# Two conditional feed-forward layers with shared and top-six routed experts

A Trainium2 kernel in raw Bass, and a series of changes to it. Each change is traced through the code, then its result is given.

Four groups of 512 tokens pass through the first layer, the conditional projection and the router; the tensor engine ranks each choice within its expert, and the vector engine prepares the slots and the (token, weight) pairs for a slot table. A ones-matrix matmul then counts the choices per expert, and the vector engine turns the counts into flags that say whether an expert needs its third tile of 128 rows. A second loop over the groups computes the shared expert, and a loop over 64 experts gathers rows by indirect DMA, transposes them, multiplies gate, up and down weights, and scatter-adds the weighted rows into three DRAM accumulators. Every engine has its own program, and explicit semaphores order all SBUF buffers, PSUM banks and DMAs; the flags choose between 256- and 384-row branches.

## The inputs

The reference program's inputs, by name, type and shape:

~~~text
x: float32 [64, 32, 256]
itok_B_0_7: int32 [64]
fside_8xS_0: float32 [8, 32]
itok_B_0_15: int32 [64]
L0_cond_weights: float32 [8, 32, 32]
L0_ffn_U: float32 [8, 256, 64]
L0_ffn_V: float32 [8, 64, 256]
L0_ffn_W1: float32 [256, 256]
L0_ffn_b1: float32 [256]
L0_ffn_W2: float32 [256, 8]
L0_ffn_b2: float32 [8]
L1_cond_W: float32 [16, 256, 256]
L1_cond_b: float32 [16, 256]
L1_ffn_gate_w: float32 [64, 256]
L1_ffn_w_gate: float32 [64, 176, 256]
L1_ffn_w_up: float32 [64, 176, 256]
L1_ffn_w_down: float32 [64, 256, 176]
L1_ffn_sh_gate: float32 [352, 256]
L1_ffn_sh_up: float32 [352, 256]
L1_ffn_sh_down: float32 [256, 352]
~~~

## The kernel

This version passes the check below. Parts that the changes do not touch are left out, as marked.

~~~python
from contextlib import ExitStack
import concourse.bass as bass
from concourse import mybir
F32 = mybir.dt.float32
BF16 = mybir.dt.bfloat16
I32 = mybir.dt.int32
U32 = mybir.dt.uint32
ALU = mybir.AluOpType
ACT = mybir.ActivationFunctionType
AX = mybir.AxisListType
P = 128
B, S, D = 64, 32, 256
N = B * S
NS0, NS1 = 8, 16
K0, R0 = 8, 64
E, TOPK, F, FS = 64, 6, 176, 352
CAP = 2 * ((N * TOPK + E - 1) // E)
DC = D // P
G = 4
GT = N // G
TG = GT // P
TT = N // P
BG = B // G
BT = P // S
KR = K0 * R0
KC = KR // P
TJ = CAP // P
LROWS = P * E * TJ
FR, FT = P, F - P
CU = 64
WROW = DC * (FR + CU + FT + FR) + D
SCH = [(0, P), (P, P), (2 * P, FS - 2 * P)]
NW = 8
UE = 4
assert TJ * P == CAP and G * GT == N and BG % NW == 0
def program(nc, x, xT, idq0, idb0, idb1, w0, fs0, W1, b1, W2, b2, VT, UT, cW, cb, gT, wblk, wdt, sgu, sd, out):
    ctx = ExitStack()
    with ctx:
        def sb(name, shape, dt=F32):
            return ctx.enter_context(nc.sbuf_tensor(name, shape, dt))
        def sem(name):
            return ctx.enter_context(nc.semaphore(name))
        rows = nc.dram_tensor("token_rows", [N + P, D], F32).ap()
        table = nc.dram_tensor("slot_table", [LROWS, 2], I32).ap()
        acc = [nc.dram_tensor(f"acc{j}", [N + P, D], F32).ap() for j in range(TJ)]
# ... lines 46 to 110 left out
        OH = sb("OH", [P, TOPK, TG * E])
        M = sb("M", [P, TG * E], BF16)
# ... lines 113 to 141 left out
        bank = [ctx.enter_context(nc.psum_tensor(f"bank{i}", [P, 512], F32)) for i in range(8)]
        bankb = bank[1][:, :].bitcast(BF16)
        def gcol(b, k, lo, n):
            o = k * (FR + CU + FT + FR) + lo
            return wb[:, b, o:o + n]
        def g_first(b, k): return gcol(b, k, 0, FR)
        def rest(b, k): return gcol(b, k, FR, CU + FT)
        def u_first(b, k): return gcol(b, k, FR + CU + FT, FR)
        def down_first(b): return wb[:, b, WROW - D:WROW]
        s_tick = sem("tick")
        s_const = sem("consts_made")
# ... lines 153 to 228 left out
        PV = 28
        @block.sync
        def _(sp):
# ... lines 232 to 247 left out
            def cond_weights(n, slot):
                which = sp.value_load(i_b1[0:1, bass.ds(n, 1)], min_val=0, max_val=NS1 - 1)
                sp.dma_start(cw_s[:, slot, :, :], cW[bass.ds(which, 1), :, :].rearrange("a (k p) n -> p (a k) n", p=P))\
                  .then_inc(s_cw[slot], 16)
# ... lines 252 to 260 left out
            def group(g, last):
                if not last:
                    sp.wait_ge(s_mix, 2 * g + 2)
                    sp.sem_inc(s_tick, 1)
                    sp.dma_start(x_g[:, :, :], x[bass.ds((g + 1) * GT, GT), :].rearrange("(t p) d -> p t d", p=P)).then_inc(s_x, 16)
                    sp.wait_ge(s_x1, 2 * g + 2)
                    sp.sem_inc(s_tick, 1)
                    sp.dma_start(xT_g[:, :, :], xT[:, bass.ds((g + 1) * GT, GT)].rearrange("(k p) n -> p k n", p=P)).then_inc(s_xT, 16)
                for m in range(BG - NW if last else BG):
                    sp.wait_ge(s_cwf, g * BG + m + 1)
# ... lines 271 to 273 left out
                sp.sem_inc(s_tick, 1)
                sp.dma_start(rows[bass.ds(g * GT, GT), :].rearrange("(t p) d -> p t d", p=P), ctok[:, :, :]).then_inc(s_rows, 16)
            with sp.Fori(0, G - 1) as g:
                group(g, False)
            group(G - 1, True)
            def weights(e, b):
                sp.dma_start(wb[:, b, :], wblk[bass.ds(e, 1), :, :].rearrange("a p n -> p (a n)")).then_inc(s_wb[b], 16)
                sp.dma_start(wt[:, b, :], wdt[bass.ds(e, 1), :, :].rearrange("a p n -> p (a n)")).then_inc(s_wb[b], 16)
            weights(0, 0)
            weights(1, 1)
            sp.wait_ge(s_scat, 16 * TOPK * TT)
            sp.dma_start(lst[:, :, :].rearrange("p n c -> p (n c)"), table.rearrange("(p n) c -> p (n c)", p=P)).then_inc(s_lst, 16)
            with sp.Fori(0, E // 2 - 1) as i:
                for b in range(2):
                    sp.wait_ge(s_dp, 2 * (2 * i + b + 1))
                    sp.sem_inc(s_tick, 1)
                    weights(2 * i + b + 2, b)
            for q in range(G):
                if q == 0:
                    for j in range(2):
                        sp.wait_ge(s_acc[j], ACC0 + 16 * E)
                    sp.wait_ge(s_land, E + 2)
                if q >= 2:
                    sp.wait_ge(s_fin, q - 1)
# ... lines 298 to 306 left out
        def _(pool):
# ... lines 308 to 328 left out
            pool.affine_select(out=selv, in_=selv, compare_op=ALU.is_ge, fill=0.0, base=0,
                               pattern=[[-3, K0], [0, R0]], channel_multiplier=1)
            pool.iota(linit[:, :, 0], [[0, E * TJ]], base=N, channel_multiplier=1).then_inc(s_const, 1)
            pool.wait_ge(s_const, 3)
            pool.affine_select(out=selv, in_=selv, compare_op=ALU.is_ge, fill=0.0, base=2,
                               pattern=[[3, K0], [0, R0]], channel_multiplier=-1)
            pool.tensor_copy(identb[:, :], ident[:, :]).then_inc(s_const, 1)
            for j in range(TJ):
                pool.dma_start(acc[j].rearrange("(p r) d -> p r d", p=P),
                               zrow[:, :].unsqueeze(1).to_broadcast([P, (N + P) // P, D])).then_inc(s_acc[j], 16)
            pool.wait_ge(s_init, 32)
            with pool.Fori(0, G) as g:
# ... lines 341 to 348 left out
                pool.sem_inc(s_pf, 1)
            def flag(field, e):
                return pool.value_load(flags[0:1, field, bass.ds(e, 1)], min_val=0, max_val=16 * (E + 1) + 32 * E)
            def gathers(e, u):
                pool.tensor_copy(ids[:, u % UE, :], lst[:, bass.ds(e * TJ, TJ), 0]).then_inc(s_ids2, 1)
                pool.tensor_copy(wcol[:, u % UE, :], lst[:, bass.ds(e * TJ, TJ), 1].bitcast(F32)).then_inc(s_ids2, 1)
                used = flag(0, e)
                pool.wait_ge(s_ids2, 2 * e + 2)
                pool.sem_inc(s_tick, 1)
                def gather(j):
                    pool.indirect_dma_start(xg[:, u % UE, j, :], None, rows,
                                            bass.IndirectOffsetOnAxis(ids[:, u % UE, j:j + 1], 0)).then_inc(s_xg[u % UE], 16)
                gather(0)
                gather(1)
                with pool.If(used > 0):
                    gather(2)
            def scatters(e, u):
                used = flag(0, e)
                landed2 = flag(1, e)
                def scatter(j):
                    pool.indirect_dma_start(acc[j], bass.IndirectOffsetOnAxis(ids[:, u % UE, j:j + 1], 0),
                                            yo[:, u % 2, j, :], None, compute_op=ALU.add).then_inc(s_acc[j], 16)
                for j in range(2):
                    pool.wait_ge(s_acc[j], ACC0 + 16 * e)
                pool.wait_ge(s_acc[2], landed2)
                pool.sem_inc(s_land, 1)
                pool.wait_ge(s_ys, e + 2)
                pool.sem_inc(s_tick, 1)
                scatter(0)
                pool.wait_ge(s_yv, e + 2)
                pool.sem_inc(s_tick, 1)
                scatter(1)
                with pool.If(used > 0):
                    scatter(2)
            pool.wait_ge(s_flags, 1)
            pool.wait_ge(s_lst, 16)
            pool.wait_ge(s_rows, 16 * G)
            gathers(0, 0)
            gathers(1, 1)
            def experts(e0, last):
                for u in range(UE):
                    e = e0 + u
                    if not (last and u >= UE - 2):
                        pool.wait_ge(s_xp, 2 * e + 2)
                        pool.sem_inc(s_tick, 1)
                        gathers(e + 2, u + 2)
                    scatters(e, u)
            with pool.Fori(0, E // UE - 1) as i:
                experts(i * UE, False)
            experts(E - UE, True)
            for j in range(2):
                pool.wait_ge(s_acc[j], ACC0 + 16 * E)
            pool.wait_ge(s_acc[2], pool.value_load(last_wait[0:1, 0:1], min_val=1, max_val=16 * (E + 1)))
            pool.sem_inc(s_land, 1)
        @block.scalar
        def _(act):
            act.sem_inc(s_ys, 1)
            act.wait_ge(s_cbp, 1)
            act.activation(cbT[:, :, :].rearrange("p k b -> p (k b)"), bank[7][:, 0:DC * B], ACT.Copy).then_inc(s_cbT, 1)
            with act.Fori(0, G) as g:
                act.wait_ge(s_mix, 2 * g + 1)
                act.activation(h0T[:, 0, :], bank[0][:, :], ACT.Copy).then_inc(s_h0, 1)
                for c in range(DC):
                    act.wait_ge(s_hp, 2 * g + 1 + c)
# ... lines 413 to 415 left out
                act.wait_ge(s_aTp, g + 1)
                act.activation(alT[:, :], bankb[0:3 * K0, 0:GT], ACT.Copy).then_inc(s_aT, 1)
                for c in range(KC):
                    act.wait_ge(s_sp, KC * g + c + 1)
                    if c >= 2:
                        act.wait_ge(s_z, KC * g + c - 1)
                    act.activation(spread[:, c % 2, :], bank[2 + c % 2][:, :], ACT.Copy).then_inc(s_spr, 1)
                for h in range(2):
                    act.wait_ge(s_x1p, 2 * g + h + 1)
                    act.activation(base[:, bass.ds(g * TG + 2 * h, 2), :],
                                   bank[4 + h][:, :].rearrange("p (t d) -> p t d", d=D), ACT.Copy).then_inc(s_base, 1)
                act.wait_ge(s_c, 2 * g + 2)
                act.activation(cT_all[:, :, bass.ds(g * GT, GT)], cT[:, :, :], ACT.Copy).then_inc(s_call, 1)
                for h in range(2):
                    act.wait_ge(s_ctp, 2 * g + h + 1)
                    act.activation(ctok[:, 2 * h:2 * h + 2, :].rearrange("p t d -> p (t d)"), bank[h][:, :], ACT.Copy).then_inc(s_ct, 1)
                act.wait_ge(s_m8, g + 1)
                act.activation(Lm[:, :, :], Lm[:, :, :], ACT.Exp).then_inc(s_m8e, 1)
                act.activation(v8m[:, :, :], v8m[:, :, :], ACT.Exp).then_inc(s_m8e, 1)
                act.wait_ge(s_rows, 16 * g + 16)
            with act.Fori(0, G) as g:
                for c, (lo, n) in enumerate(SCH):
                    act.wait_ge(s_sh, len(SCH) * g + c + 1)
                    act.activation(sil[0:n, c, :], bank[2 * c][0:n, :], ACT.Silu).then_inc(s_sil, 1)
            def by_size(used, work):
                act.sem_inc(s_tick, 1)
                with act.If(used > 0):
                    work(CAP)
                with act.Else():
                    work(2 * P)
            def flag(e):
                return act.value_load(flags[0:1, 0, bass.ds(e, 1)], min_val=0, max_val=1)
            def tokens(e, u):
                used = flag(e)
                act.wait_ge(s_xp, 2 * e + 1)
                by_size(used, lambda n: act.activation(xgT[:, u % 2, 0, 0:n], bank[0][:, 0:n], ACT.Copy).then_inc(s_xs, 1))
            def expert(e, u, last):
                def silus(n):
                    act.activation(sg[:, 0, 0:n], bank[2][:, 0:n], ACT.Silu).then_inc(s_sg, 1)
                    act.wait_ge(s_gu, 3 * e + 3)
                    act.activation(sg[0:FT, 1, 0:n], bank[4][0:FT, 0:n], ACT.Silu).then_inc(s_sg, 1)
                used = flag(e)
                act.wait_ge(s_gu, 3 * e + 1)
                by_size(used, silus)
                if not last:
                    tokens(e + 1, u + 1)
                act.wait_ge(s_ids2, 2 * e + 2)
                act.wait_ge(s_land, e + 1)
                act.wait_ge(s_dp, 2 * e + 1)
                act.activation(yo[:, u % 2, 0, :], bank[5][:, 0:D], ACT.Copy, scale=wcol[:, u % UE, 0:1]).then_inc(s_ys, 1)
            act.wait_ge(s_flags, 1)
            tokens(0, 0)
            with act.Fori(0, E // UE - 1) as i:
                for u in range(UE):
                    expert(i * UE + u, u, False)
            for u in range(UE):
                expert(E - UE + u, u, u == UE - 1)
        @block.vector
        def _(dve):
            v = nc.vector
            done = [0, 0]
            def link(ins, g=0):
                done[1] += 1
                ins.then_inc(s_v, 1)
                dve.wait_ge(s_v, g * PV + (done[0] + done[1]))
            dve.sem_inc(s_yv, 1)
            v.memset(mc[:, :, :], 0.0)
            v.memset(gath0[:, :, :], 0.0)
            v.memset(bd[:, :, :], 0.0)
            dve.wait_ge(s_const, 1)
            v.tensor_copy(iota64[:, :], iota_i[:, :])
            v.tensor_copy(e_off[:, :], e_off_i[:, :])
            link(v.tensor_copy(pcol[:, :], pcol_i[:, :]))
            dve.wait_ge(s_ids, 48)
            v.tensor_copy(f_q0[:, :], i_q0[:, :])
            v.tensor_copy(f_b0[:, :], i_b0[:, :])
            link(v.tensor_copy(f_b1[:, :], i_b1[:, :]))
            v.tensor_scalar(oh1[:, :], f_b1[:, :], pcol[0:NS1, 0:1], None, ALU.is_equal).then_inc(s_dve0, 1)
            link(v.tensor_scalar(f_b0[:, :], f_b0[:, :], pcol[0:NS0, 0:1], None, ALU.is_equal))
            dve.wait_ge(s_wall, 16 * (BT + 1))
            v.tensor_tensor(bias0[:, :, :], f_b0[:, :].unsqueeze(2).to_broadcast([NS0, B, S]),
                            fs_s[:, :].unsqueeze(1).to_broadcast([NS0, B, S]), ALU.mult)
            for n in range(NS0):
                last = v.tensor_scalar(maskq[:, n, :], f_q0[:, :], float(n), None, ALU.is_equal)
            link(last)
            for n in range(NS0):
# ... lines 502 to 506 left out
            done[0], done[1] = done[1], 0
            with dve.Fori(0, G) as g:
                done[1] = 0
                dve.wait_ge(s_mix, 2 * g + 2)
# ... lines 511 to 536 left out
                for c in range(DC):
                    v.tensor_tensor(cT[:, c, :].rearrange("p (b s) -> p b s", s=S),
                                    bank[6 + c][:, :].rearrange("p (b s) -> p b s", s=S),
                                    cbT[:, c, bass.ds(g * BG, BG)].unsqueeze(2).to_broadcast([P, BG, S]), ALU.add).then_inc(s_c, 1)
                dve.wait_ge(s_rp, g + 1)
                link(v.tensor_copy(Ls[:, :, :].rearrange("p t e -> p (t e)"), bank[2][:, 0:TG * E]), g)
# ... lines 543 to 558 left out
                with nc.allow_low_precision(reason="counts up to 16 are exact"):
                    link(v.reduce_sum(M[:, :], OH[:, :, :].rearrange("p k n -> p n k"), AX.X), g)
                    for t in range(TG):
                        last = v.tensor_tensor(mc[:, t + 1, :], mc[:, t, :], M[:, t * E:(t + 1) * E], ALU.add)
                        if t < TG - 1:
                            link(last, g)
# ... lines 565 to 569 left out
                link(v.reduce_sum(s6[:, :], v8m[:, :, 0:TOPK], AX.X), g)
                link(v.tensor_scalar(s6[:, :], s6[:, :], 1e-20, None, ALU.add), g)
                link(v.reciprocal(s6[:, :], s6[:, :]), g)
                dve.wait_ge(s_pf, g + 1)
                v.tensor_tensor(pair[:, :, :, 1].bitcast(F32), v8m[:, :, 0:TOPK],
                                s6[:, :].unsqueeze(2).to_broadcast([P, TG, TOPK]), ALU.mult)
                v.tensor_copy(pair[:, :, :, 0], tokid[:, bass.ds(g * TG, TG)].unsqueeze(2).to_broadcast([P, TG, TOPK]))
                dve.wait_ge(s_rk, g + 1)
                v.tensor_scalar(sa[:, :], bank[3][:, 0:TG * E], float(P), float(1 - LROWS), ALU.is_ge, ALU.mult)
                v.tensor_scalar(sbb[:, :], bank[3][:, 0:TG * E], float(2 * P), float(1 - LROWS), ALU.is_ge, ALU.mult)
                v.scalar_tensor_tensor(sc[:, :].rearrange("p (t e) -> p t e", e=E), bank[3][:, 0:TG * E].rearrange("p (t e) -> p t e", e=E),
                                       float(E * TJ), e_off[:, :].unsqueeze(1).to_broadcast([P, TG, E]), ALU.mult, ALU.add).then_inc(s_rkr, 1)
                dve.wait_ge(s_rkr, g + 1)
                link(v.tensor_tensor(sa[:, :], sa[:, :], sbb[:, :], ALU.add), g)
                link(v.tensor_tensor(sc[:, :], sc[:, :], sa[:, :], ALU.add), g)
                link(v.tensor_tensor(OH[:, :, :], OH[:, :, :], sc[:, :].unsqueeze(1).to_broadcast([P, TOPK, TG * E]), ALU.mult), g)
                link(v.reduce_sum(slf[:, :, :], OH[:, :, :].rearrange("p k (t e) -> p k t e", e=E), AX.X), g)
                v.tensor_copy(sli[:, :, :], slf[:, :, :]).then_inc(s_pair, 1)
                assert done[1] == PV, done
            steps = [0]
            def flink(ins):
                steps[0] += 1
                ins.then_inc(s_fl, 1)
                dve.wait_ge(s_fl, steps[0])
            dve.wait_ge(s_cnt, 1)
            flink(v.tensor_scalar(third[:, :], bank[7][:, 0:E], float(2 * P) + 0.5, None, ALU.is_ge))
            flink(v.tensor_tensor_scan(seen[:, :], ones16[:, :], third[:, :], 0.0, ALU.mult, ALU.add))
            v.tensor_copy(flags[:, 0, :], third[:, :])
            flink(v.tensor_tensor(fl[:, :], seen[:, :], third[:, :], ALU.subtract))
            flink(v.tensor_scalar(flags[:, 1, :], fl[:, :], 16.0, float(ACC0), ALU.mult, ALU.add))
            flink(v.tensor_scalar(fl[:, :], seen[:, :], 16.0, float(ACC0), ALU.mult, ALU.add))
            v.tensor_copy(last_wait[:, :], fl[:, E - 1:E])
            for u in range(UE):
                last = v.tensor_tensor_scan(seen[:, u:E:UE], ones16[:, 0:E:UE], third[:, u:E:UE], 0.0, ALU.mult, ALU.add)
            flink(last)
            v.tensor_copy(fl[:, :], xw_i[:, :]).then_inc(s_fl, 1)
            steps[0] += 1
            dve.wait_ge(s_fl, steps[0])
            flink(v.scalar_tensor_tensor(fl[:, :], seen[:, :], 16.0, fl[:, :], ALU.mult, ALU.add))
            v.tensor_copy(flags[:, 2, :], fl[:, :]).then_inc(s_flags, 1)
            dve.wait_ge(s_base, 2 * G)
            with dve.Fori(0, G) as g:
                for c, (lo, n) in enumerate(SCH):
                    dve.wait_ge(s_sil, len(SCH) * g + c + 1)
                    v.tensor_tensor(hs[0:n, c, :], sil[0:n, c, :], bank[2 * c + 1][0:n, :], ALU.mult).then_inc(s_hs, 1)
                for h in range(2):
                    dve.wait_ge(s_sdp, 2 * g + h + 1)
                    rows2 = base[:, bass.ds(g * TG + 2 * h, 2), :]
                    v.tensor_tensor(rows2, rows2, bank[6 + h][:, :].rearrange("p (t d) -> p t d", d=D), ALU.add).then_inc(s_sb, 1)
            def by_size(used, work):
                dve.sem_inc(s_tick, 1)
                with dve.If(used > 0):
                    work(CAP)
                with dve.Else():
                    work(2 * P)
            def flag(e):
                return dve.value_load(flags[0:1, 0, bass.ds(e, 1)], min_val=0, max_val=1)
            def tokens(e, u):
                used = flag(e)
                dve.wait_ge(s_xp, 2 * e + 2)
                by_size(used, lambda n: v.tensor_copy(xgT[:, u % 2, 1, 0:n], bank[1][:, 0:n]).then_inc(s_xv, 1))
            def expert(e, u, last):
                def hidden(n):
                    v.tensor_tensor(hh[:, u % 2, 0, 0:n], sg[:, 0, 0:n], bank[3][:, 0:n], ALU.mult).then_inc(s_hh, 1)
                    dve.wait_ge(s_sg, 2 * e + 2)
                    v.tensor_tensor(hh[0:FT, u % 2, 1, 0:n], sg[0:FT, 1, 0:n], bank[4][CU:CU + FT, 0:n], ALU.mult).then_inc(s_hh, 1)
                used = flag(e)
                dve.wait_ge(s_sg, 2 * e + 1)
                dve.wait_ge(s_gu, 3 * e + 2)
                by_size(used, hidden)
                if not last:
                    tokens(e + 1, u + 1)
                used = flag(e)
                dve.wait_ge(s_ids2, 2 * e + 2)
                dve.wait_ge(s_land, e + 1)
                dve.wait_ge(s_dp, 2 * e + 1)
                def rows_out(j):
                    return v.tensor_scalar(yo[:, u % 2, j, :], bank[5 + j][:, 0:D], wcol[:, u % UE, j:j + 1], None, ALU.mult)
                dve.sem_inc(s_tick, 1)
                with dve.If(used > 0):
                    rows_out(2)
                dve.wait_ge(s_dp, 2 * e + 2)
                rows_out(1).then_inc(s_yv, 1)
            tokens(0, 0)
            with dve.Fori(0, E // UE - 1) as i:
                for u in range(UE):
                    expert(i * UE + u, u, False)
            for u in range(UE):
                expert(E - UE + u, u, u == UE - 1)
            for q in range(G):
                dve.wait_ge(s_yin[q % 2], 16 * TJ * (q // 2 + 1))
                part = base[:, q * TG:(q + 1) * TG, :]
                for j in range(TJ):
                    last = v.tensor_tensor(part, part, yin[q % 2][:, j, :, :], ALU.add)
                    if j < TJ - 1:
                        last.then_inc(s_cv, 1)
                        dve.wait_ge(s_cv, q * (TJ - 1) + j + 1)
                last.then_inc(s_fin, 1)
        @block.tensor
        def _(pe):
            mm, tr = nc.tensor.matmul, nc.tensor.transpose
            pe.wait_ge(s_w, 16 * 8)
            pe.wait_ge(s_dve0, 2)
            pe.wait_ge(s_const, 4)
            for c in range(DC):
                last = mm(bank[7][:, c * B:(c + 1) * B], cbs[:, c * P:(c + 1) * P], oh1[:, :], start=True, stop=True)
            last.then_inc(s_cbp, 1)
            pe.wait_ge(s_cbT, 1)
            with pe.Fori(0, G) as g:
                pe.wait_ge(s_x, 16 * g + 16)
                for c in range(DC):
                    for t in range(TG):
                        o = bank[c][:, t * P:(t + 1) * P]
                        mm(o, x_g[:, t, c * P:(c + 1) * P], bd[:, bass.ds(g * TG + t, 1), :].rearrange("p a n -> p (a n)"),
                           start=True, stop=False)
                        last = mm(o, ones8[:, :], bias0[:, bass.ds((g * TG + t) * BT, BT), :].rearrange("p b s -> p (b s)"),
# ... lines 686 to 692 left out
                def vx(o):
                    for c in range(DC):
                        last = mm(bank[4 + o][:, :], VTs[:, c, o * P:(o + 1) * P], h0T[:, c, :], start=c == 0, stop=c == DC - 1)
                    last.then_inc(s_vx, 1)
# ... lines 697 to 710 left out
                for c in range(KC):
                    if c >= 2:
                        pe.wait_ge(s_spr, KC * g + c - 1)
                    mm(bank[2 + c % 2][:, :], sel[:, c * P:(c + 1) * P], alT[:, :], start=True, stop=True).then_inc(s_sp, 1)
                pe.wait_ge(s_z, KC * g + KC)
                for o in range(DC):
                    for c in range(KC):
                        last = mm(bank[o][:, :], UTs[:, c, o * P:(o + 1) * P], z[:, c, :], start=c == 0, stop=c == KC - 1)
                    last.then_inc(s_up, 1)
                pe.wait_ge(s_x1, 2 * g + 2)
                for t in range(TG):
                    for c in range(DC):
                        last = tr(bank[4 + t // 2][:, (t % 2) * D + c * P:(t % 2) * D + (c + 1) * P], x1T[:, c, t * P:(t + 1) * P], ident[:, :])
                    if t % 2:
                        last.then_inc(s_x1p, 1)
                for m in range(BG):
                    pe.wait_ge(s_cw[m % NW], 16 * (BG // NW * g + m // NW + 1))
                    for o in range(DC):
                        for c in range(DC):
                            last = mm(bank[6 + o][:, m * S:(m + 1) * S], cw_s[:, m % NW, c, o * P:(o + 1) * P],
                                      x1T[:, c, m * S:(m + 1) * S], start=c == 0, stop=c == DC - 1)
                    last.then_inc(s_cwf, 1)
                pe.wait_ge(s_c, 2 * g + 2)
                for t in range(TG):
                    for c in range(DC):
                        last = mm(bank[2][:, t * E:(t + 1) * E], cT[:, c, t * P:(t + 1) * P], gTs[:, c, :], start=c == 0, stop=c == DC - 1)
                last.then_inc(s_rp, 1)
                for t in range(TG):
                    for c in range(DC):
                        last = tr(bank[t // 2][:, (t % 2) * D + c * P:(t % 2) * D + (c + 1) * P], cT[:, c, t * P:(t + 1) * P], ident[:, :])
                    if t % 2:
                        last.then_inc(s_ctp, 1)
                pe.wait_ge(s_M, g + 1)
                for t in range(TG):
                    mm(bank[3][:, t * E:(t + 1) * E], tri[:, :], M[:, t * E:(t + 1) * E], start=True, stop=False)
                    last = mm(bank[3][:, t * E:(t + 1) * E], onesb[:, :], mc[:, t, :], start=False, stop=True)
                last.then_inc(s_rk, 1)
                pe.wait_ge(s_ct, 2 * g + 2)
                pe.wait_ge(s_rkr, g + 1)
            mm(bank[7][:, 0:E], onesb[:, :], mc[:, TG, :], start=True, stop=True).then_inc(s_cnt, 1)
            pe.wait_ge(s_ws, 16 * (1 + len(SCH)))
            pe.wait_ge(s_call, G)
            with pe.Fori(0, G) as g:
                for s_, (lo, n) in enumerate(SCH):
                    for a in range(2):
                        for c in range(DC):
                            last = mm(bank[2 * s_ + a][0:n, :], sgus[:, c, a, lo:lo + n], cT_all[:, c, bass.ds(g * GT, GT)],
                                      start=c == 0, stop=c == DC - 1)
                    last.then_inc(s_sh, 1)
                pe.wait_ge(s_hs, len(SCH) * (g + 1))
                for t in range(TG):
                    for s_, (lo, n) in enumerate(SCH):
                        last = mm(bank[6 + t // 2][:, (t % 2) * D:(t % 2 + 1) * D], hs[0:n, s_, t * P:(t + 1) * P], sds[0:n, s_, :],
                                  start=s_ == 0, stop=s_ == len(SCH) - 1)
                    if t % 2:
                        last.then_inc(s_sdp, 1)
                pe.wait_ge(s_sb, 2 * g + 2)
            def flag(field, e):
                return pe.value_load(flags[0:1, field, bass.ds(e, 1)], min_val=0, max_val=16 * (E + 1) + 32 * E)
            def by_size(used, work):
                with pe.If(used > 0):
                    work(TJ)
                with pe.Else():
                    work(2)
            def tokens(e, u):
                def work(tiles):
                    for c in range(DC):
                        for j in range(tiles):
                            last = tr(bank[c][:, j * P:(j + 1) * P], xg[:, u % UE, j, c * P:(c + 1) * P], ident[:, :])
                        last.then_inc(s_xp, 1)
                used = flag(0, e)
                pe.wait_ge(s_xg[u % UE], flag(2, e))
                by_size(used, work)
            def expert(e, n2, u, last):
                b = u % 2
                def gate_up(tiles):
                    n = tiles * P
                    for o, w, m in ((2, g_first, FR), (3, u_first, FR), (4, rest, CU + FT)):
                        for c in range(DC):
                            ins = mm(bank[o][0:m, 0:n], w(b, c), xgT[:, b, c, 0:n], start=c == 0, stop=c == DC - 1)
                        ins.then_inc(s_gu, 1)
                def down(j):
                    o = bank[5 + j][:, 0:D]
                    mm(o, hh[:, b, 0, j * P:(j + 1) * P], down_first(b), start=True, stop=False)
                    return mm(o, hh[0:FT, b, 1, j * P:(j + 1) * P], wt[:, b, :], start=False, stop=True)
                used = flag(0, e)
                pe.wait_ge(s_wb[b], 32 * n2)
                pe.wait_ge(s_xs, e + 1)
                pe.wait_ge(s_xv, e + 1)
                by_size(used, gate_up)
                if not last:
                    tokens(e + 1, u + 1)
                used = flag(0, e)
                pe.wait_ge(s_hh, 2 * e + 2)
                pe.wait_ge(s_ys, e + 1)
                pe.wait_ge(s_yv, e + 1)
                with pe.If(used > 0):
                    down(2)
                down(0).then_inc(s_dp, 1)
                down(1).then_inc(s_dp, 1)
            pe.wait_ge(s_flags, 1)
            tokens(0, 0)
            with pe.Fori(0, E // UE - 1) as i:
                for u in range(UE):
                    expert(i * UE + u, i * (UE // 2) + u // 2 + 1, u, False)
            for u in range(UE):
                expert(E - UE + u, (E - UE) // 2 + u // 2 + 1, u, u == UE - 1)
IN = ["x", "xT", "idq0", "idb0", "idb1", "w0", "fs0", "W1", "b1", "W2", "b2", "VT", "UT", "cW", "cb", "gT", "wblk", "wdt", "sgu", "sd"]
def kernel(x, itok_B_0_7, fside_8xS_0, itok_B_0_15, L0_cond_weights, L0_ffn_U, L0_ffn_V, L0_ffn_W1, L0_ffn_b1,
           L0_ffn_W2, L0_ffn_b2, L1_cond_W, L1_cond_b, L1_ffn_gate_w, L1_ffn_w_gate, L1_ffn_w_up, L1_ffn_w_down,
           L1_ffn_sh_gate, L1_ffn_sh_up, L1_ffn_sh_down):
    import numpy as np
    import concourse.bacc as bacc
    from concourse.bass_utils import run_bass_kernel_spmd
    x2 = np.asarray(x).reshape(N, D)
    ids0, ids1 = np.asarray(itok_B_0_7), np.asarray(itok_B_0_15)
    def packed(w_gate, w_up, w_down):
        g = np.asarray(w_gate).transpose(0, 2, 1).reshape(E, DC, P, F).transpose(0, 2, 1, 3)
        u = np.asarray(w_up).transpose(0, 2, 1).reshape(E, DC, P, F).transpose(0, 2, 1, 3)
        gap = np.zeros((E, P, DC, CU - FT), g.dtype)
        gu = np.concatenate([g, gap, u[..., FR:], u[..., :FR]], axis=3).reshape(E, P, WROW - D)
        d = np.asarray(w_down).transpose(0, 2, 1)
        return np.concatenate([gu, d[:, :FR]], axis=2), d[:, FR:]
    wblk, wdt = packed(L1_ffn_w_gate, L1_ffn_w_up, L1_ffn_w_down)
    arrays = {
        "x": x2, "xT": x2.T,
        "idq0": np.repeat(ids0.reshape(TT, BT).T, S, axis=0),
        "idb0": np.repeat(ids0.reshape(1, B), NS0, axis=0),
        "idb1": np.repeat(ids1.reshape(1, B), NS1, axis=0),
        "w0": L0_cond_weights, "fs0": fside_8xS_0,
        "W1": L0_ffn_W1, "b1": np.asarray(L0_ffn_b1).reshape(DC, P).T, "W2": L0_ffn_W2, "b2": L0_ffn_b2,
        "VT": np.asarray(L0_ffn_V).reshape(KR, D).T,
        "UT": np.asarray(L0_ffn_U).transpose(0, 2, 1).reshape(KR, D),
        "cW": L1_cond_W, "cb": L1_cond_b, "gT": np.asarray(L1_ffn_gate_w).T,
        "wblk": wblk, "wdt": wdt,
        "sgu": np.stack([np.asarray(L1_ffn_sh_gate).T, np.asarray(L1_ffn_sh_up).T], axis=1),
        "sd": np.asarray(L1_ffn_sh_down).T,
    }
    nc = bacc.Bacc("TRN2", target_bir_lowering=False, num_devices=1)
    aps = []
    for name in IN:
        a = np.ascontiguousarray(arrays[name])
        arrays[name] = a
        aps.append(nc.dram_tensor(f"in_{name}", a.shape, mybir.dt.from_np(a.dtype), kind="ExternalInput").ap())
    out = nc.dram_tensor("out_y", (N, D), F32, kind="ExternalOutput").ap()
    program(nc, *aps, out)
    r = run_bass_kernel_spmd(nc, [{f"in_{k}": a for k, a in arrays.items()}], core_ids=[0])
    return r.results[0]["out_y"].reshape(B, S, D)
~~~

## The check

Each version is built for the chip and then run in the instruction-level simulator with its race detector on. The run must end, and the outputs must be finite and agree with the reference within bounds. A version can fail by a data race (a PSUM bank conflict among them), a semaphore race, a deadlock, NaN or inf, wrong values, a read of memory that it has not written, or a refusal by the build. The simulator fills memory that was never written with NaN and refuses most reads of bytes that still belong to an earlier tile.

## Change 1, to the kernel above

~~~diff
--- before.py
+++ after.py
@@ -438,7 +438,6 @@
                     act.wait_ge(s_sh, len(SCH) * g + c + 1)
                     act.activation(sil[0:n, c, :], bank[2 * c][0:n, :], ACT.Silu).then_inc(s_sil, 1)
             def by_size(used, work):
-                act.sem_inc(s_tick, 1)
                 with act.If(used > 0):
                     work(CAP)
                 with act.Else():
@@ -446,17 +445,15 @@
             def flag(e):
                 return act.value_load(flags[0:1, 0, bass.ds(e, 1)], min_val=0, max_val=1)
             def tokens(e, u):
-                used = flag(e)
                 act.wait_ge(s_xp, 2 * e + 1)
-                by_size(used, lambda n: act.activation(xgT[:, u % 2, 0, 0:n], bank[0][:, 0:n], ACT.Copy).then_inc(s_xs, 1))
+                by_size(flag(e), lambda n: act.activation(xgT[:, u % 2, 0, 0:n], bank[0][:, 0:n], ACT.Copy).then_inc(s_xs, 1))
             def expert(e, u, last):
                 def silus(n):
                     act.activation(sg[:, 0, 0:n], bank[2][:, 0:n], ACT.Silu).then_inc(s_sg, 1)
                     act.wait_ge(s_gu, 3 * e + 3)
                     act.activation(sg[0:FT, 1, 0:n], bank[4][0:FT, 0:n], ACT.Silu).then_inc(s_sg, 1)
-                used = flag(e)
                 act.wait_ge(s_gu, 3 * e + 1)
-                by_size(used, silus)
+                by_size(flag(e), silus)
                 if not last:
                     tokens(e + 1, u + 1)
                 act.wait_ge(s_ids2, 2 * e + 2)
@@ -592,7 +589,7 @@
                 ins.then_inc(s_fl, 1)
                 dve.wait_ge(s_fl, steps[0])
             dve.wait_ge(s_cnt, 1)
-            flink(v.tensor_scalar(third[:, :], bank[7][:, 0:E], float(2 * P) + 0.5, None, ALU.is_ge))
+            flink(v.tensor_scalar(third[:, :], bank[3][:, 0:E], float(2 * P) + 0.5, None, ALU.is_ge))
             flink(v.tensor_tensor_scan(seen[:, :], ones16[:, :], third[:, :], 0.0, ALU.mult, ALU.add))
             v.tensor_copy(flags[:, 0, :], third[:, :])
             flink(v.tensor_tensor(fl[:, :], seen[:, :], third[:, :], ALU.subtract))
@@ -617,7 +614,6 @@
                     rows2 = base[:, bass.ds(g * TG + 2 * h, 2), :]
                     v.tensor_tensor(rows2, rows2, bank[6 + h][:, :].rearrange("p (t d) -> p t d", d=D), ALU.add).then_inc(s_sb, 1)
             def by_size(used, work):
-                dve.sem_inc(s_tick, 1)
                 with dve.If(used > 0):
                     work(CAP)
                 with dve.Else():
@@ -625,9 +621,8 @@
             def flag(e):
                 return dve.value_load(flags[0:1, 0, bass.ds(e, 1)], min_val=0, max_val=1)
             def tokens(e, u):
-                used = flag(e)
                 dve.wait_ge(s_xp, 2 * e + 2)
-                by_size(used, lambda n: v.tensor_copy(xgT[:, u % 2, 1, 0:n], bank[1][:, 0:n]).then_inc(s_xv, 1))
+                by_size(flag(e), lambda n: v.tensor_copy(xgT[:, u % 2, 1, 0:n], bank[1][:, 0:n]).then_inc(s_xv, 1))
             def expert(e, u, last):
                 def hidden(n):
                     v.tensor_tensor(hh[:, u % 2, 0, 0:n], sg[:, 0, 0:n], bank[3][:, 0:n], ALU.mult).then_inc(s_hh, 1)
@@ -645,7 +640,6 @@
                 dve.wait_ge(s_dp, 2 * e + 1)
                 def rows_out(j):
                     return v.tensor_scalar(yo[:, u % 2, j, :], bank[5 + j][:, 0:D], wcol[:, u % UE, j:j + 1], None, ALU.mult)
-                dve.sem_inc(s_tick, 1)
                 with dve.If(used > 0):
                     rows_out(2)
                 dve.wait_ge(s_dp, 2 * e + 2)
@@ -747,7 +741,7 @@
                 last.then_inc(s_rk, 1)
                 pe.wait_ge(s_ct, 2 * g + 2)
                 pe.wait_ge(s_rkr, g + 1)
-            mm(bank[7][:, 0:E], onesb[:, :], mc[:, TG, :], start=True, stop=True).then_inc(s_cnt, 1)
+            mm(bank[3][:, 0:E], onesb[:, :], mc[:, TG, :], start=True, stop=True).then_inc(s_cnt, 1)
             pe.wait_ge(s_ws, 16 * (1 + len(SCH)))
             pe.wait_ge(s_call, G)
             with pe.Fori(0, G) as g:
~~~

The change removes the `s_tick` increments before the scalar and vector branches, loads most flags after the waits, and moves the count matmul and its vector read from `bank[7]` to `bank[3]`. Two things are to be checked: whether the read into `third` is ordered before any later matmul into `bank[3]`, and whether each branch body stays ordered behind the wait before its `If`.

`mm(bank[3][:, 0:E], onesb[:, :], mc[:, TG, :], ...)` raises `s_cnt`, and `dve.wait_ge(s_cnt, 1)` puts the read into `third` behind that matmul. The read itself raises `s_fl`, which the vector engine awaits. After the count matmul the tensor engine waits for `s_ws` and for `s_call`, which the scalar engine's `cT_all` copies raise in the group loop. Then it writes `bank[2 * s_ + a]`: `s_ = 1`, `a = 1` is `bank[3]`, all 128 partitions. The wait tied to the vector engine's later work, `pe.wait_ge(s_hs, len(SCH) * (g + 1))`, comes after all six banks are written. The shared-expert write and the `third` read therefore share `bank[3]` unordered, which the Trainium skill's PSUM page calls a collision with wrong data for the reader.

In the branches, `act.wait_ge(s_xp, 2 * e + 1)` and `dve.wait_ge(s_xp, 2 * e + 2)` precede the flag load and the `If` in their own streams, and waits on `s_gu`, `s_sg` or `s_dp` precede the others. Those bodies stay ordered; the bank does not.

Verdict: it fails with a data race.

Result: the version failed with a data race.

~~~text
PsumBankConflict: PSUM bank conflict (core 0): DVE READ(bank3) and the earlier PE WRITE(bank3) both use PSUM bank 3, partitions 0-31, and nothing orders them: the earlier instruction is PE instruction #603 and engine DVE is only synchronized with PE instructions through #595. Two engines may not access one 2048-byte PSUM bank within the same 32-partition quadrant at the same time, reads included and whether or not their bytes overlap (here partitions 0-127 on PE and 0-127 on DVE): the bank is one single-ported RAM per partition and the hardware does not arbitrate. On trn2 the NEFF runs to completion and NRT reports TRAINIUM_NC_ERROR_TYPE_PSUM_COLLISION (NRT_EXEC_COMPLETED_WITH_ERR, code 1004), a colliding read can return corrupted data and a colliding Activation or DVE write is mostly dropped; measured for every pairing of a PE write, an Activation read or write and a DVE read or write in one block, clean across quadrants and across banks. Order the two with a semaphore wait, or put them on different banks. (neuron-cc's scheduler fences such pairs, in a pass concourse does not run; Tile serializes the accesses to each PSUM bank.)
[cut]
~~~

## Change 2, to the kernel above

~~~diff
--- before.py
+++ after.py
@@ -384,14 +384,13 @@
             pool.wait_ge(s_lst, 16)
             pool.wait_ge(s_rows, 16 * G)
             gathers(0, 0)
-            gathers(1, 1)
             def experts(e0, last):
                 for u in range(UE):
                     e = e0 + u
-                    if not (last and u >= UE - 2):
+                    if not (last and u == UE - 1):
                         pool.wait_ge(s_xp, 2 * e + 2)
                         pool.sem_inc(s_tick, 1)
-                        gathers(e + 2, u + 2)
+                        gathers(e + 1, u + 1)
                     scatters(e, u)
             with pool.Fori(0, E // UE - 1) as i:
                 experts(i * UE, False)
~~~

The change makes the gpsimd engine gather one expert ahead instead of two, dropping the initial `gathers(1, 1)` and calling `gathers(e + 1, u + 1)` before `scatters(e, u)`. Two things are to be checked: whether the gathers for expert `e + 1` are issued without a wait that itself depends on them, and whether the `ids`, `wcol` and `xg` slots and their `s_ids2` and `s_xg` counts match every consumer's.

`gathers(0, 0)` runs first, and trip `e` issues `gathers(e + 1, u + 1)` after `pool.wait_ge(s_xp, 2 * e + 2)`, the transposes of experts 0 to `e`. Ahead of it on the gpsimd engine stands `scatters(e - 1)`, which awaits the output rows of expert `e - 1`. Those rows need that expert's `down` calls, which follow `tokens(e, u)` on the tensor engine, and `tokens` needs `gathers(e)` from trip `e - 1`. Every link leads to an earlier gather, so no circle closes.

The calls number 1 + 60 + 3 = 64, one per expert. Expert `e + 1` takes slot `(u + 1) % UE`, the `u % UE` its consumers index. Two `s_ids2` increments per call give `2 * e + 2` after expert `e`, as both engines ask, and each expert still adds its two or three gathers to its own `s_xg` slot in order, as `flag(2, e)` counts. The slot last held expert `e - 3`: its transposes lie below the `s_xp` count, its `wcol` reads precede its scatters, and `scatters(e - 2)` awaited all of those on `s_acc`. Reuse is ordered.

Verdict: it passes the check.

Result: the version passed the check.

## Change 3, to the kernel above

~~~diff
--- before.py
+++ after.py
@@ -460,10 +460,9 @@
                 if not last:
                     tokens(e + 1, u + 1)
                 act.wait_ge(s_ids2, 2 * e + 2)
-                act.wait_ge(s_land, e + 1)
-                act.wait_ge(s_dp, 2 * e + 1)
+                act.wait_ge(s_acc[0], ACC0 - 16 + 16 * e)
+                act.wait_ge(s_dp, TJ * e + 1)
                 act.activation(yo[:, u % 2, 0, :], bank[5][:, 0:D], ACT.Copy, scale=wcol[:, u % UE, 0:1]).then_inc(s_ys, 1)
-            act.wait_ge(s_flags, 1)
             tokens(0, 0)
             with act.Fori(0, E // UE - 1) as i:
                 for u in range(UE):
@@ -478,7 +477,7 @@
                 done[1] += 1
                 ins.then_inc(s_v, 1)
                 dve.wait_ge(s_v, g * PV + (done[0] + done[1]))
-            dve.sem_inc(s_yv, 1)
+            dve.sem_inc(s_yv, 2)
             v.memset(mc[:, :, :], 0.0)
             v.memset(gath0[:, :, :], 0.0)
             v.memset(bd[:, :, :], 0.0)
~~~

The change makes the scalar engine's row output wait on `s_acc[0]` and `TJ * e + 1` of `s_dp`, drops its `s_flags` wait, and starts `s_yv` at 2. Two things are to be checked: whether `s_dp` can reach `TJ * e + 1` for every expert before anything depends on that output, and whether `s_yv` thresholds still mean the vector engine has finished the awaited rows.

`down(0)` and `down(1)` each raise `s_dp` once and `down(2)` raises nothing, so expert `e` ends at `2 * e + 2`. The scalar engine awaits `3 * e + 1`: 1 at expert 0, 4 at expert 1, both reachable, but 7 at expert 2 against 6. The seventh increment is expert 3's `down(0)`, behind `pe.wait_ge(s_ys, e + 1)` at 4, and `s_ys` stays at 3 until expert 2's row is written. That circle closes at expert 2.

`rows_out(1).then_inc(s_yv, 1)` adds one per expert, and `scatters` awaits `pool.wait_ge(s_yv, e + 2)` before `scatter(1)`. For expert 0 the threshold is 2, which `dve.sem_inc(s_yv, 2)` meets before any row exists. Once `s_ys` is 2, `scatter(1)` reads `yo[:, 0, 1, :]`. The vector engine's write of those bytes awaits `s_dp` at 2 and `s_land` at 1, and the gpsimd engine raises that `s_land` before the scatter. The DMA read and the vector write of one row are unordered. This is expert 0, so the race is met before the circle at expert 2.

Verdict: it fails with a data race.

Result: the version failed with a data race.

~~~text
RaceCondition: Single-core race (core 0)
WRITE(yo) without proper synchronization with prior op READ(yo) that updates rows_added1 to 32, but this WRITE only waited on rows_added1 >= 16. The prior op is SDMA packets on SWDGE queue 0 (qPoolDynamic) engines 0,1,2,3,4,5,6,7,8,9,10,11,12,13,14,15 (#106 on engine 0).
Prior Instruction I-1085 :  PL DMACopy out=[dt.float32@acc1_set:[[256, 2176], [1, 256]]] in=[dt.float32@yo_set+256:[[1536, 128], [1, 256]], dt.int32@ids_set+1:[[12, 128], [1, 1]], R[Pool_last_index_1083]] queue=qPoolDynamic mode=Copy oob_is_err=True cce_op=AluOpType.add single_packet=False ant_dge_precooked=False  update:S[rows_added1]+=16
[cut]
~~~
